# A change to a kernel

A Trainium2 kernel in raw Bass. Each change is traced through the code before it is run; then its result is given, and at the end why.

## The inputs

From the reference program:

~~~python
kernel_name = 'mk_seq_postln_d1_jaxref_r4_8f460c'
~~~

The reference program's inputs, by name, type and shape:

~~~text
L0_attn_x: float32 [1, 4096, 256]
L0_attn_Wd_q_w: float32 [256, 128]
L0_attn_Wd_q_b: float32 [128]
L0_attn_Wu_q_w: float32 [128, 256]
L0_attn_Wu_q_b: float32 [256]
L0_attn_Wq_r_w: float32 [128, 256]
L0_attn_Wq_r_b: float32 [256]
L0_attn_Wk_r_w: float32 [256, 256]
L0_attn_Wk_r_b: float32 [256]
L0_attn_Wd_kv_w: float32 [256, 128]
L0_attn_Wd_kv_b: float32 [128]
L0_attn_Wu_k_w: float32 [128, 256]
L0_attn_Wu_k_b: float32 [256]
L0_attn_Wu_v_w: float32 [128, 256]
L0_attn_Wu_v_b: float32 [256]
L0_attn_Wo_w: float32 [256, 256]
L0_attn_Wo_b: float32 [256]
L0_ffn_weight_int8: int8 [256, 256]
L0_ffn_weight_scale: float32 [256, 1]
L0_ffn_bias: float32 [256]
~~~

## The kernel

This version passes the check below. Parts that the changes do not touch are left out, as marked.

~~~python
import numpy as np
import concourse.bass as bass
from concourse import mybir
from contextlib import ExitStack
S = 4096
D = 256
DQ = 128
H = 16
HD = D // H
EPS = 1e-5
SCALE = 1.0 / float(np.sqrt(np.float32(H + DQ + DQ)))
CH = 512
NCH = S // CH
HALF = S // 2
TH = HALF // 128
NT = 2 * H
PAIRS = NT // 2
KT = S // 128
QB = HALF // CH
BATCHES1 = ((TH, 22), (22, 28), (28, KT))
# ... lines 21 to 92 stand in the diff
Q_SCALE = float(np.float32(SCALE / np.log(2.0) * 2.0 ** 8))
UNIT = 2.0 ** 14
EXP_SCALE = float(np.float32(np.log(2.0) / UNIT))
# ... lines 96 to 98 left out
LEAD = 0.013534166053898067
POLY = [float(np.float32(c / LEAD)) for c in
        (0.50996422, 0.31201605, 0.16661336, -0.0021252)]
V_SCALE = float(np.float32(LEAD / 2))
# ... lines 103 to 115 left out
def build(nc, xT_d, x_d, w_d, bias_d, rows_d, tab_d, sel_d, ident_d, w8_d, out_d,
# ... lines 117 to 126 left out
    with ctx:
        def sb(name, shape, dt):
            return ctx.enter_context(nc.sbuf_tensor(name, shape, dt))
        def sem(name):
            return ctx.enter_context(nc.semaphore(name))
        def dram(name, shape, dt):
            return nc.dram_tensor(name, shape, dt).ap()
# ... lines 134 to 170 left out
        Vh = [sb(f"Vh{p}", [128, KT, 2 * HD], fp32) for p in range(2)]
# ... lines 172 to 181 left out
        small = sb("small", [128, 10], fp32)
        absmax = sb("absmax", [128, 4], fp32)
        xs = sb("xs", [128, 2], fp32)
        flag = sb("flag", [1, 1], int32)
        kmax = sb("kmax", [H, 6], fp32)
        gmax = sb("gmax", [128, H], fp32)
        grest = sb("grest", [H, 128], fp32)
        gpart = sb("gpart", [H, 3, 128], bf16)
        bn = sb("bn", [128, 32, 6], fp32)
# ... lines 191 to 196 stand in the diff
            a = arena[:, at:at + n]
            if dt != fp32:
# ... lines 199 to 211 left out
        V = arena[:, 22 * K1:30 * K1].rearrange("p (h t r) -> p h t r", h=H, r=HD)
        P = arena[:, 0:RING * CH]
# ... lines 214 to 217 left out
        Y = cut(22 * K1, (KT, D))
# ... lines 219 to 228 left out
        def heads_out(half, k, at, n, rows=slice(0, 128)):
# ... lines 230 to 232 left out
        PS = ctx.enter_context(nc.psum_tensor("PS", [128, 8 * CH], fp32))
        def bank(b, n=1):
            return PS[:, b * CH:(b + n) * CH]
# ... lines 236 to 255 left out
        s_v0 = sem("first_values")
# ... lines 257 to 261 left out
        s_ones = sem("ones_made")
# ... lines 263 to 296 left out
        class Attention:
            def __init__(self, tag):
# ... lines 299 to 317 left out
                self.am = sem(f"{tag}quarter_abs_max")
        fast, full = Attention("a_"), Attention("f_")
        b_qk = sem("block_scores")
        b_bits = sem("block_bits")
# ... lines 322 to 327 stand in the diff
        GRP = 8
        STEPS = 8
# ... lines 330 to 336 stand in the diff
                low = 64 * half
                for at, first, n in ((0, 0, 2), (2, 0, 1)):
                    sp.dma_start(Kst[par][low + HD * at:low + HD * (at + n), :],
                                 k_rows[first:first + n, ds(h, 1), :, half * HALF:(half + 1) * HALF]
                                 .rearrange("a h r c -> (a h) r c")).then_inc(s, 16)
                for at, first, n in ((0, 0, 1), (1, 0, 2)):
                    sp.dma_start(Qst[par][low + HD * at:low + HD * (at + n), :],
                                 q_rows[first:first + n, ds(t, 1), :, :]
                                 .rearrange("a h r c -> (a h) r c")).then_inc(s, 16)
        def load_shift(sp, s, t, par):
# ... lines 347 to 352 stand in the diff
        def load_thirds(sp, s, t):
            h = t % H
            def head_rows(src, at, first, n, copies):
                part = src[first:first + n, ds(at, 1), :, :].rearrange("a h r c -> (a h) r c")
                return part if n == copies else part.broadcast_to([copies, HD, part.shape[2]])
            first = 0
            for n in (3, 2, 1):
                sp.dma_start(K3[HD * first:HD * (first + n), :], head_rows(k3_rows, h, 0, n, n)).then_inc(s, 16)
                sp.dma_start(Q3[HD * first:HD * (first + n), :], head_rows(q3_rows, t, 3 - n, 1, n)).then_inc(s, 16)
                first += n
        def store_head(sp, a, t, count, par):
            sp.wait_ge(a.norm, NORM0 + NSTEP * count + 5)
            for j in range(QB):
# ... lines 366 to 378 stand in the diff
            for k, rows in parts:
                sp.dma_start(heads_out(half, k, 0, HALF, rows),
                             o_dram[half, k * 128 + rows.start:k * 128 + rows.stop, :]).then_inc(a.heads[half], 16)
        EVERY, MOST = slice(0, 128), slice(0, 128 - 2 * HD)
        def last_heads(sp, a):
            for par in range(2):
                first = 128 - (2 - par) * HD
                sp.wait_ge(a.norm, NORM0 + NSTEP * (NT - 2 + par) + 5)
                for j in range(QB):
                    sp.dma_start(heads_out(1, 1, j * CH, CH, slice(first, first + HD)),
                                 o_norm[par][32 * j:32 * j + HD, :]).then_inc(a.last, 16)
        def attention_tensor(pe, a):
            def score_block(out, par, kt, j):
                low = 64 * (kt // UPPER)
                at = kt % UPPER * 128
# ... lines 394 to 470 stand in the diff
                                        w[:, W_O + k * D:W_O + (k + 1) * D], start=k == 0, stop=k == 1)
            last.then_inc(s_bo, 1)
        def project_tile(t, out, cs=(0, 1), starts=True, stops=True):
            for c in cs:
                last = nc.tensor.matmul(out, heads_out(t // TH, c, t % TH * 128, 128),
                                        w[:, W_O + c * D:W_O + (c + 1) * D], start=c == 0 and starts, stop=c == 1 and stops)
            return last
        PROJECT = (5, 6, 7)
        def project_half(pe, a, half):
            pe.wait_ge(a.heads[half], 16 * 2)
            for g in range(TH // 2):
# ... lines 482 to 484 left out
                for k in range(2):
                    at = PROJECT[g % len(PROJECT)] * CH + k * D
                    last = project_tile(2 * n + k, PS[:, at:at + D])
                last.then_inc(a.proj, 1)
            pe.wait_ge(a.added, TH // 2 * (half + 1))
        def serial_attention_tensor(pe, a):
            with pe.Fori(0, NT) as t:
                pe.wait_ge(a.stack[0], 7 * 16 * (t + 1))
                pe.wait_ge(a.vh[0], 16 * (t + 1))
                for kt in range(KT):
                    pe.wait_ge(a.exp, 1 + KT * t + kt)
                    for j in range(QB):
                        last = nc.tensor.matmul(bank(j), K3[0:KM, kt * 128:(kt + 1) * 128],
# ... lines 498 to 502 left out
                    for j in range(QB):
                        last = nc.tensor.matmul(PS[32 * j:32 * j + 32, OT * CH:(OT + 1) * CH],
# ... lines 505 to 536 left out
        def add_tiles(dve, a, n, b):
            y2 = Y[:, 2 * n:2 * n + 2, :]
            dve.wait_ge(a.proj, n + 1)
            nc.vector.tensor_tensor(y2, bank(b).rearrange("p (a b) -> p a b", a=2), y2, ALU.add).then_inc(a.added, 1)
# ... lines 541 to 543 left out
        def tile_stats(s, n):
            for t in (2 * n, 2 * n + 1):
                nc.vector.bn_stats(bn[:, t, :], Y[:, t, :]).then_inc(s, 1)
        def tile_moments(s, n):
            for t in (2 * n, 2 * n + 1):
                nc.vector.bn_aggr(mv[:, t, :], bn[:, t, :]).then_inc(s, 1)
# ... lines 550 to 555 left out
        def deviation(s, first, end):
            nc.scalar.activation(rstd[:, first:end], mv[:, first:end, 1], ACT.Sqrt, bias=small[:, 6:7]).then_inc(s, 1)
        def inverse(dve, s, count, first, end):
            nc.vector.reciprocal(rstd[:, first:end], rstd[:, first:end]).then_inc(s, 1)
            dve.wait_ge(s, count + 1)
            nc.vector.scalar_tensor_tensor(out=nmr[:, first:end], in0=mv[:, first:end, 0], scalar=-1.0,
                                           in1=rstd[:, first:end], op0=ALU.mult, op1=ALU.mult).then_inc(s, 1)
        def norm_by_vector(s, tiles):
            for t in tiles:
                nc.vector.tensor_scalar(Y[:, t, :], Y[:, t, :], rstd[:, t:t + 1], nmr[:, t:t + 1],
                                        ALU.mult, ALU.add).then_inc(s, 1)
        def norm_by_scalar(s, tiles):
            for t in tiles:
                nc.scalar.activation(Y[:, t, :], Y[:, t, :], ACT.Identity, bias=nmr[:, t:t + 1],
                                     scale=rstd[:, t:t + 1]).then_inc(s, 1)
        def largest(s, q):
            nc.vector.tensor_reduce(absmax[:, q:q + 1], Y[:, 8 * q:8 * q + 8, :].rearrange("p t n -> p (t n)"),
                                    AX, ALU.max, apply_absolute_value=True).then_inc(s, 1)
# ... lines 574 to 576 left out
        def add_ffn_bias(s, half, first=0, end=TH):
            for t in range(first, end):
                nc.gpsimd.tensor_tensor(Z[half][:, t, :], Y[:, TH * half + t, :], fb, ALU.add).then_inc(s, 1)
        VECTOR_ROUNDS = 7
        def scale_and_round(engine, part, s, done):
            q = qf[:, part * 1024:(part + 1) * 1024]
            engine.tensor_scalar(q, Y[:, 4 * part:4 * part + 4, :].rearrange("p t n -> p (t n)"), xs[:, 1:2], -128.0,
# ... lines 584 to 605 stand in the diff
            sums = turned.rearrange("p (b r) -> p b r", r=32)[:, :, HD]
            nc.vector.reciprocal(sum_inv[:, :], sums).then_inc(a.norm, 1)
            dve.wait_ge(a.norm, base + 3)
            nc.vector.transpose(row_inv.rearrange("p (b r) -> p b r", r=32),
                                sum_inv[:, :].unsqueeze(2).to_broadcast([128, few, 32])).then_inc(a.norm, 1)
            dve.wait_ge(a.out[par], 1 + 16 * QB * i)
            dve.wait_ge(a.norm, base + 4)
            nc.vector.tensor_tensor(o_norm[par], o_raw, row_inv, ALU.mult).then_inc(a.norm, 1)
            nc.vector.scalar_tensor_tensor(out=sums_ok[:, :], in0=sums, scalar=sum_low,
                                           in1=sums_ok[:, :], op0=ALU.is_ge, op1=ALU.mult).then_inc(a.norm, 1)
            dve.wait_ge(a.norm, base + 6)
            nc.vector.scalar_tensor_tensor(out=sums_ok[:, :], in0=sums, scalar=SUM_HIGH,
                                           in1=sums_ok[:, :], op0=ALU.is_le, op1=ALU.mult).then_inc(a.norm, 1)
            dve.wait_ge(a.norm, base + 7)
        def block_bits(dve, n, j):
# ... lines 621 to 686 stand in the diff
            def load_x(c, par):
                sp.dma_start(xT[par], xT_d[:, ds(c * CH, CH)].rearrange("(k p) c -> p k c", k=2)).then_inc(s_x[par], 16)
# ... lines 689 to 737 left out
            for par in range(2):
                for half in range(2):
                    sp.dma_start(Qst[par][64 * half + HK:64 * half + HK + 1, :],
                                 shift[par:par + 1, 0:HALF]).then_inc(fast.stack[par], 16)
            for half in range(2):
                sp.wait_ge(s_shift, half + 1)
                sp.dma_start(m_dram[half, :, :], shift[:, half * HALF:(half + 1) * HALF]).then_inc(s_m, 16)
            sp.wait_ge(s_ev, E0 + KT // 2)
# ... lines 746 to 757 stand in the diff
            sp.wait_ge(s_flag, 1)
            bad = sp.value_load(flag[0:1, 0:1], min_val=0, max_val=1)
            with sp.If(bad == 1):
                for half in range(2):
                    for cc in range(NCH // 2):
                        for m, n in enumerate("kq"):
# ... lines 764 to 805 left out
        def _(pe):
# ... lines 807 to 833 left out
            def make_values(first, end, evacuated):
                for n in range(first, end):
                    pe.wait_ge(s_ev, E0 + evacuated[n - first])
                    for k in range(2):
                        kt = 2 * n + k
                        at = VALUE_BANKS[n] * CH + k * D
                        last = nc.tensor.matmul(PS[:, at:at + D], ctkv[:, kt * 128:(kt + 1) * 128],
                                                w[:, W_UV:W_UV + D], start=True, stop=True)
                    last.then_inc(s_mm, 1)
            def lengths(n, half, first_bank):
                for c in range(NCH // 2):
                    for k in range(2):
                        at = half * HALF + c * CH
                        last = nc.tensor.matmul(PS[0:H, (first_bank + c) * CH:(first_bank + c + 1) * CH], sel[:, k, :],
# ... lines 848 to 866 left out
            make_values(12, 16, (12, 12, 12, 12))
            pe.wait_ge(s_shift, 2)
# ... lines 869 to 878 stand in the diff
                    pe.wait_ge(fast.norm, NORM0 + NSTEP * (NT - 1) + 1)
                if t % 2 == 0:
                    nc.tensor.matmul(bank(t % TH // 2), identb[0:1, :], zero_row[:, :], start=True, stop=False)
                project_tile(t, PS[:, t % TH * D:(t % TH + 1) * D], (0,), starts=False)
            pe.wait_ge(fast.last, 16 * 2 * QB)
            for t in range(TH, KT):
                last = project_tile(t, PS[:, t % TH * D:(t % TH + 1) * D], (1,), stops=t % 2 == 1)
# ... lines 886 to 892 left out
            with pe.If(bad == 1):
                with pe.Fori(0, NT) as t:
                    pe.wait_ge(g_in, 6 * 16 * (t + 1))
                    pe.wait_ge(g_m, 1 + 4 * t)
                    for qt in range(HALF // 128):
                        pe.wait_ge(g_red, 1 + HALF // 128 * t + qt)
                        for c in range(NCH):
                            last = nc.tensor.matmul(bank(c), Q3[0:KR, qt * 128:(qt + 1) * 128],
# ... lines 901 to 947 left out
        def _(act):
# ... lines 949 to 977 left out
            def values_out(first, end):
                for n in range(first, end):
                    act.wait_ge(s_mm, GRP * NCH + n + 1)
                    b = VALUE_BANKS[n]
                    for k in range(2):
                        kt = 2 * n + k
                        last = nc.scalar.activation(
# ... lines 985 to 987 left out
            def shifts(half, first_bank):
                act.wait_ge(s_len, 3 + half)
                act.wait_ge(s_dve, ST0 + STEPS * NCH + 4)
                nc.scalar.activation(shift[:, half * HALF:(half + 1) * HALF],
                                     PS[0:H, first_bank * CH:first_bank * CH + HALF], ACT.Sqrt,
                                     scale=kmax[:, 3:4]).then_inc(s_shift, 1)
            values_out(0, 8)
            nc.scalar.activation(xs[:, 0:1], small[:, 6:7], ACT.Sqrt)
            values_out(8, 12)
            shifts(0, 4)
# ... lines 998 to 1015 stand in the diff
            with act.If(bad == 1):
                nc.scalar.activation(xs[:, 0:1], small[:, 6:7], ACT.Exp)
                serial_attention_scalar(act, full)
                act.wait_ge(full.mv, KT)
                deviation(full.sd, 0, KT)
# ... lines 1021 to 1051 left out
        def _(pool):
            pool.sem_inc(s_rope, RP0)
# ... lines 1054 to 1064 stand in the diff
                    base = RP0 + ROPE * (2 * i + par)
                    for m, n in enumerate("kq"):
                        a, b = A[n][par][0:TURNED, :], B[n][par]
                        pool.wait_ge(s_swap[n][par], 32 * (i + 1))
                        nc.gpsimd.tensor_tensor(b, b, tab[par][:, 1, :], ALU.mult).then_inc(s_rope, 1)
                        nc.gpsimd.tensor_tensor(a, a, tab[par][:, 0, :], ALU.mult).then_inc(s_rope, 1)
                        pool.wait_ge(s_rope, base + 3 * m + 2)
# ... lines 1072 to 1082 stand in the diff
            bad = pool.value_load(flag[0:1, 0:1], min_val=0, max_val=1)
            with pool.If(bad == 1):
                pool.wait_ge(full.y, 16)
                add_out_bias(full.yb)
# ... lines 1087 to 1099 left out
        def _(dve):
# ... lines 1101 to 1104 left out
            for a in (fast, full):
                dve.sem_inc(a.pv, PV0)
                dve.sem_inc(a.qk, QK0)
                dve.sem_inc(a.norm, NORM0)
                for p in range(2):
                    dve.sem_inc(a.out[p], 1)
# ... lines 1111 to 1116 stand in the diff
            nc.vector.tensor_scalar(bias[:, B_KR:B_QR], bias[:, B_KR:B_QR], K_SCALE, None, ALU.mult).then_inc(s_scaled, 1)
            nc.vector.tensor_scalar(bias[:, B_QR:B_UV], bias[:, B_QR:B_UV], Q_SCALE, None, ALU.mult).then_inc(s_scaled, 1)
            dve.wait_ge(s_scaled, 2)
            for n, (b, c) in enumerate(((B_KR, B_UK), (B_QR, B_UQ))):
# ... lines 1121 to 1134 left out
            with dve.Fori(0, NCH // 2) as i:
                for par in range(2):
                    c = 2 * i + par
                    base = ST0 + STEPS * c
# ... lines 1139 to 1154 left out
            base = ST0 + STEPS * NCH
# ... lines 1156 to 1158 left out
            dve.wait_ge(s_dve, base + 2)
            nc.vector.tensor_tensor(kmax[:, 2:3], kmax[:, 0:1], kmax[:, 1:2], ALU.max).then_inc(s_dve, 1)
            dve.wait_ge(s_dve, base + 3)
            nc.vector.tensor_scalar(kmax[:, 3:4], kmax[:, 2:3], FRACTION ** 2 / SHIFT_K ** 2, None, ALU.mult).then_inc(s_dve, 1)
            for half, first in ((0, 4), (1, 0)):
# ... lines 1164 to 1170 stand in the diff
                dve.wait_ge(s_range, 2)
                for n in range(3):
                    nc.vector.tensor_scalar(range_ok[:, n:n + 1], kmax[:, (2, 4, 5)[n]:(2, 4, 5)[n] + 1],
# ... lines 1174 to 1186 left out
            def ffn_weights():
                nc.vector.tensor_tensor(wscaled, w8[:, :, :], fs2, ALU.mult).then_inc(s_wp, 1)
                for n in range(3):
                    dve.wait_ge(s_wp, 2 * n + 1)
                    nc.vector.tensor_copy(wparts[n], wscaled).then_inc(s_wp, 1)
                    if n < 2:
# ... lines 1193 to 1221 stand in the diff
            for g in range(TH // 2 + 2):
                n = TH // 2 + g
                if g < TH // 2:
                    add_tiles(dve, fast, n, g)
                if 1 <= g <= TH // 2:
                    dve.wait_ge(fast.added, n)
                    tile_stats(fast.bn, n - 1)
                if g >= 2:
                    dve.wait_ge(fast.bn, 2 * n - 2)
# ... lines 1231 to 1243 stand in the diff
            with dve.If(bad == 1):
                with dve.Fori(0, 2) as half:
# ... lines 1246 to 1333 left out
def kernel(**inputs):
# ... lines 1335 to 1365 left out
    for name, a in arrays.items():
        given[name + "_dram"] = a = np.ascontiguousarray(a)
        args.append(nc.dram_tensor(name + "_dram", a.shape, mybir.dt.from_np(a.dtype), kind="ExternalInput").ap())
    args.append(nc.dram_tensor("out", (S, D), mybir.dt.float32, kind="ExternalOutput").ap())
# ... lines 1370 to 1372 left out
~~~

## The check

Each version is built for the chip and then run in the instruction-level simulator with its race detector on. The run must end, and the outputs must be finite and agree with the reference within bounds. A version can fail by a data race, a semaphore race, a deadlock, NaN or inf, wrong values, a read of memory that it has not written, or a refusal by the build. The simulator fills memory that was never written with NaN and refuses most reads of bytes that still belong to an earlier tile.

## Change 1, to the kernel above

~~~diff
--- before.py
+++ after.py
@@ -21,72 +21,72 @@
 BATCHES2 = ((0, 12), (12, 22), (22, KT))
 UPPER = KT // 2
 BY_VECTOR = (15, 30, 31)
-ORDER = [(kt, j) for n in range(14) for j in range(QB) for kt in (n, UPPER + n)] + [(14, j) for j in range(QB)]
-assert len(ORDER) == (KT - len(BY_VECTOR)) * QB
-SLOT_BANKS = ((0, 4), (4, 2))
+FIRST_BY_VECTOR = (15,)
+SLOTS, SLOT = 3, 2
 D_BANK, OT = 6, 7
-UNIT_BLOCKS = sum(n for _, n in SLOT_BANKS)
-UNITS = 4
-RING = UNITS * UNIT_BLOCKS
-def make_groups():
-    groups = []
-    for par in range(2):
-        left = list(ORDER)
-        while left:
-            n = SLOT_BANKS[len(groups) % 2][1]
-            groups.append((par, left[:n]))
-            left = left[n:]
-    return groups
-GROUPS = make_groups()
-NG = len(GROUPS)
-CYCLES = 2 * len(BY_VECTOR)
-STEPS_A_CYCLE = NG // CYCLES
-assert NG % 2 == 0 and NG == CYCLES * STEPS_A_CYCLE
-BLOCK_STEPS = (0, 3, 6, 9)
-AHEAD = 2
-def group_place(g):
-    return g // 2 % UNITS * UNIT_BLOCKS + g % 2 * SLOT_BANKS[0][1]
-PLACE = {(par, kt, j): group_place(g) + n for g, (par, blocks) in enumerate(GROUPS) for n, (kt, j) in enumerate(blocks)}
+RING = 24
+def by_vector(t):
+    return BY_VECTOR if t else FIRST_BY_VECTOR
+def head_blocks(t):
+    low, high = ([kt for kt in half if kt not in by_vector(t)] for half in (range(UPPER), range(UPPER, KT)))
+    both = min(len(low), len(high))
+    blocks = [b for n in range(both) for j in range(QB) for b in ((low[n], j), (high[n], j))]
+    return blocks + [(kt, j) for kt in low[both:] + high[both:] for j in range(QB)]
+HEAD_BLOCKS = [head_blocks(t) for t in range(NT)]
+GROUPS = [(t, blocks[n:n + SLOT]) for t, blocks in enumerate(HEAD_BLOCKS) for n in range(0, len(blocks), SLOT)]
+STEPS_ALL = len(GROUPS)
+HEAD_STEP = [next(g for g, (of, _) in enumerate(GROUPS) if of == t) for t in range(NT)] + [STEPS_ALL]
+TILES = [(t, kt) for t in range(NT) for kt in by_vector(t)]
+CYCLES = len(TILES)
+PLACE = {(t, kt, j): (g * SLOT + k) % RING for g, (t, blocks) in enumerate(GROUPS) for k, (kt, j) in enumerate(blocks)}
+PERIOD = (HEAD_STEP[2] - HEAD_STEP[1]) / len(BY_VECTOR)
+SPREAD, BLOCK_PHASE, VALUE_PHASE = 0.9, 1, 0
+HEAD_GAP = 6
+COPY_EARLY = 3
+START = 0
+def block_step(n):
+    c, j = divmod(n, QB)
+    s = START + int(c * PERIOD + j * PERIOD * SPREAD / QB)
+    while s % SLOTS != BLOCK_PHASE:
+        s += 1
+    return s
+BLOCK_STEP = [min(block_step(n), STEPS_ALL - 1) for n in range(QB * CYCLES)]
+assert BLOCK_STEP == sorted(BLOCK_STEP)
 def make_values():
-    ready = []
-    for g, (par, blocks) in enumerate(GROUPS):
-        ready += [(g, par, kt) for kt, j in blocks if [b for b in ORDER if b[0] == kt][-1] == (kt, j)]
-    for c in range(CYCLES):
-        ready.append((STEPS_A_CYCLE * c + 6, c // len(BY_VECTOR), BY_VECTOR[c % len(BY_VECTOR)]))
-    at = [[] for _ in range(NG)]
-    earliest = 3
-    for par in range(2):
-        step = earliest
-        for g, _, kt in sorted(r for r in ready if r[1] == par):
+    at = [[] for _ in range(STEPS_ALL + 1)]
+    step = 0
+    for t in range(NT):
+        first = HEAD_STEP[t]
+        ready = [(first + n // SLOT, kt) for n, (kt, j) in enumerate(HEAD_BLOCKS[t]) if j == QB - 1]
+        for kt in by_vector(t):
+            last = QB * TILES.index((t, kt)) + 2 * QB - 1
+            done = BLOCK_STEP[last] + 5 if last < len(BLOCK_STEP) else STEPS_ALL
+            ready.append((max(done, first + HEAD_GAP + 6), kt))
+        step = max(step, first + HEAD_GAP)
+        for g, kt in sorted(ready):
             step = max(step, g)
-            while step < NG - 1 and (step % 2 == 0 or len(at[step]) == 2):
+            while step < STEPS_ALL and (step % SLOTS != VALUE_PHASE or len(at[step]) == 2):
                 step += 1
-            at[min(step, NG - 1)].append((par, kt))
-        earliest = step + 2
+            at[min(step, STEPS_ALL)].append((t, kt))
+        step += 1
     return at
 VALUES = make_values()
 VALUE_ORDER = [v for at in VALUES for v in at]
-assert [par for par, _ in VALUE_ORDER] == [0] * KT + [1] * KT
-def value_count(par, kt):
-    return VALUE_ORDER.index((par, kt)) + 1
-def group_needs(g):
-    mine = {group_place(g) + n for n in range(len(GROUPS[g][1]))}
-    need = None
-    for back in range(1, 2 * NG):
-        pair, other = divmod(g - back, NG)
-        par, blocks = GROUPS[other]
-        for n, (kt, _) in enumerate(blocks):
-            if group_place(other) + n in mine:
-                mine.discard(group_place(other) + n)
-                count = 2 * KT * pair + value_count(par, kt)
-                need = count if need is None else max(need, count)
-        if not mine:
-            return need
-    raise AssertionError
+assert [t for t, _ in VALUE_ORDER] == [t for t in range(NT) for _ in range(KT)]
+VALUE_COUNT = {v: n + 1 for n, v in enumerate(VALUE_ORDER)}
+VALUES_END = [max(s for s, at in enumerate(VALUES) if any(of == t for of, _ in at)) for t in range(NT)]
+def ring_need(g):
+    before = g - RING // SLOT
+    return max(VALUE_COUNT[GROUPS[before][0], kt] for kt, _ in GROUPS[before][1]) if before >= 0 else 0
+VALUES_FIRST = [min(s for s, at in enumerate(VALUES) if any(of == t for of, _ in at)) for t in range(NT)] + [STEPS_ALL]
+COPY_AFTER = {max(n for n, s in enumerate(BLOCK_STEP) if s <= VALUES_FIRST[t + 1] - COPY_EARLY): t for t in range(NT)}
+assert len(COPY_AFTER) == NT
 HK = 3 * HD
-PROJECT_PAIR = 9
-STATS_PAIR = 10
-NORM_PAIR = 11
+PROJECT_CYCLE = next(c for c in range(CYCLES) if BLOCK_STEP[QB * c + QB - 1] >= HEAD_STEP[TH + 1])
+PROJECT_STEP = {BLOCK_STEP[QB * (PROJECT_CYCLE + n) + QB - 1] + 4: n for n in range(TH)}
+STATS_BLOCK = QB * (PROJECT_CYCLE + TH)
+NORM_BLOCK = STATS_BLOCK + TH + 12
+assert len(PROJECT_STEP) == TH and NORM_BLOCK + TH + 8 < QB * CYCLES
 KR = 6 * HD
 KM = KR + 3
 K_SCALE = 2.0 ** 6
@@ -191,6 +191,7 @@
         mv = sb("mv", [128, 32, 2], fp32)
         rstd = sb("rstd", [128, 32], fp32)
         nmr = sb("nmr", [128, 32], fp32)
+        minus_half = sb("minus_half", [128, TH], fp32)
         arena = sb("arena", [128, 30 * 1024], fp32)
         def cut(at, shape, dt=fp32):
             n = int(np.prod(shape)) // (2 if dt in (bf16, fp16) else 1)
@@ -322,6 +323,9 @@
         b_split = sem("bits_split")
         b_poly = sem("polynomial_step")
         b_exp = sem("vector_exps")
+        p_proj = sem("first_tiles_projected")
+        p_added = sem("first_residuals_added")
+        p_rs = sem("first_inverse_deviations")
         PV0, QK0, NORM0 = 2 * KT, 2, 14
         NSTEP = 7
         EV0, ST0, RP0 = 8, 16, 12
@@ -330,7 +334,6 @@
         ROPE = 6
         E0 = EV0 + GRP * NCH
         VALUE_BANKS = [4, 5, 6, 7, 4, 5, 6, 7, 0, 1, 2, 3, 4, 5, 6, 7]
-        PER_PAIR = CYCLES * QB
         def load_stack(sp, s, t, par):
             h = t % H
             for half in range(2):
@@ -347,6 +350,9 @@
             for half in range(2):
                 sp.dma_start(Qst[par][64 * half + HK:64 * half + HK + 1, :], m_rows[ds(t, 1), :]).then_inc(s, 16)
         STACK_INC = 10 * 16
+        NOT_FIRST = [kt for kt in BY_VECTOR if kt not in FIRST_BY_VECTOR]
+        assert NOT_FIRST == list(range(KT - len(NOT_FIRST), KT))
+        ONES_ALL = 3 + len(by_vector(0)) + len(by_vector(1)) + 1
         def load_values(sp, s, t, par):
             sp.dma_start(Vh[par][:, :, 0:HD],
                          v_dram[ds(t % H, 1), :, :].rearrange("a p (t r) -> (a p) t r", r=HD)).then_inc(s, 16)
@@ -366,13 +372,13 @@
                 sp.dma_start(o_rows[ds(t, 1), :, j * CH:(j + 1) * CH].rearrange("a r c -> (a r) c"),
                              o_norm[par][32 * j:32 * j + HD, :]).then_inc(a.out[par], 16)
         def attention_sync(sp, a, first, end):
-            with sp.Fori(first, end) as i:
-                for par in range(2):
-                    sp.wait_ge(a.qk, QK0 + NG * i + NG // 2 * (par + 1))
-                    load_stack(sp, a.stack[par], 2 * i + 2 + par, par)
-                    load_shift(sp, a.stack[par], 2 * i + 2 + par, par)
-                    store_head(sp, a, 2 * i + par, 2 * i + par, par)
-                    load_values(sp, a.vh[par], 2 * i + 2 + par, par)
+            for t in range(first, end):
+                par = t % 2
+                sp.wait_ge(a.qk, QK0 + HEAD_STEP[t + 1])
+                load_stack(sp, a.stack[par], t + 2, par)
+                load_shift(sp, a.stack[par], t + 2, par)
+                store_head(sp, a, t, t, par)
+                load_values(sp, a.vh[par], t + 2, par)
         def load_heads(sp, a, half, parts):
             for par in range(2):
                 sp.wait_ge(a.out[par], 1 + 16 * QB * (PAIRS // 2 if half == 0 else PAIRS - 1))
@@ -394,77 +400,61 @@
                 return nc.tensor.matmul(out, Kst[par][low:low + HK + 1, at:at + 128],
                                         Qst[par][low:low + HK + 1, j * CH:(j + 1) * CH], start=True, stop=True)
             def scores(g):
-                par, blocks = GROUPS[g]
+                t, blocks = GROUPS[g]
+                if g == HEAD_STEP[t]:
+                    pe.wait_ge(a.stack[t % 2], STACK_INC * (t // 2 + 1))
                 for k, (kt, j) in enumerate(blocks):
-                    last = score_block(bank(SLOT_BANKS[g % 2][0] + k), par, kt, j)
+                    last = score_block(bank(g % SLOTS * SLOT + k), t % 2, kt, j)
                 last.then_inc(a.qk, 1)
-            def block(n, par, kt, j):
-                pe.wait_ge(b_bits, n)
-                score_block(bank(D_BANK), par, kt, j).then_inc(b_qk, 1)
-            def cycle_block(i, c, j):
-                after, of = divmod(c + AHEAD, CYCLES)
-                par = of // len(BY_VECTOR)
-                if of % len(BY_VECTOR) == 0 and j == 0:
-                    pe.wait_ge(a.stack[par], STACK_INC * (i + after + 1))
-                block(PER_PAIR * i + QB * (c + AHEAD) + j, par, BY_VECTOR[of % len(BY_VECTOR)], j)
-            def values(i, par, kt):
-                if VALUE_ORDER.index((par, kt)) == KT * par:
-                    pe.wait_ge(a.vh[par], 16 * (i + 1))
-                    pe.wait_ge(a.norm, NORM0 + NSTEP * (2 * i + par) - NSTEP + 1)
-                vector = kt in BY_VECTOR
+            def block(n):
+                c, j = divmod(n, QB)
+                t, kt = TILES[c]
+                if j == 0 and kt == by_vector(t)[0]:
+                    pe.wait_ge(a.stack[t % 2], STACK_INC * (t // 2 + 1))
+                if j == 0 and PROJECT_CYCLE < c <= PROJECT_CYCLE + TH:
+                    pe.wait_ge(p_added, c - PROJECT_CYCLE)
+                if n:
+                    pe.wait_ge(b_bits, n)
+                score_block(bank(D_BANK), t % 2, kt, j).then_inc(b_qk, 1)
+            def values(t, kt):
+                first, last_kt = VALUE_ORDER[KT * t][1], VALUE_ORDER[KT * t + KT - 1][1]
+                if kt == first:
+                    pe.wait_ge(a.vh[t % 2], 16 * (t // 2 + 1))
+                    if t:
+                        pe.wait_ge(a.norm, NORM0 + NSTEP * (t - 1) + 1)
+                    if t == 2:
+                        pe.wait_ge(s_ones, ONES_ALL)
+                vector = kt in by_vector(t)
                 if vector:
-                    c = BY_VECTOR.index(kt) + par * len(BY_VECTOR)
-                    pe.wait_ge(b_exp, CYCLES * i + c + 1)
-                first, last_kt = VALUE_ORDER[KT * par][1], VALUE_ORDER[KT * par + KT - 1][1]
+                    c = TILES.index((t, kt))
+                    pe.wait_ge(b_exp, c + 1)
                 for j in range(QB):
-                    at = None if vector else PLACE[par, kt, j]
+                    at = None if vector else PLACE[t, kt, j]
                     moving = poly[c % 2][:, j * CH:(j + 1) * CH] if vector else P[:, at * CH:(at + 1) * CH]
                     last = nc.tensor.matmul(PS[32 * j:32 * j + 32, OT * CH:(OT + 1) * CH],
-                                            Vh[par][:, kt, :], moving, start=kt == first, stop=kt == last_kt)
+                                            Vh[t % 2][:, kt, :], moving, start=kt == first, stop=kt == last_kt)
                 last.then_inc(a.pv, 1)
-            def project_step(n):
-                pe.wait_ge(b_bits, PER_PAIR * PROJECT_PAIR + QB * AHEAD + 3 * n + 1)
-                for k in range(2):
-                    last = project_tile(2 * n + k, PS[:, D_BANK * CH + k * D:D_BANK * CH + (k + 1) * D])
-                last.then_inc(a.proj, 1)
-            def pair(i, more=True, project=False):
-                for s in range(NG):
-                    c, at = divmod(s, STEPS_A_CYCLE)
-                    pe.wait_ge(a.exp, NG * i + s + 1)
-                    if s + 2 < NG:
-                        scores(s + 2)
-                    elif more:
-                        scores(s + 2 - NG)
-                    if at in BLOCK_STEPS and (more or c + AHEAD < CYCLES):
-                        n = QB * c + BLOCK_STEPS.index(at)
-                        if project and n and (n - 1) % 3 == 0:
-                            pe.wait_ge(a.added, (n - 1) // 3 + 1)
-                        cycle_block(i, c, BLOCK_STEPS.index(at))
-                    if project and at - 1 in BLOCK_STEPS:
-                        n = QB * c + BLOCK_STEPS.index(at - 1)
-                        if n % 3 == 0:
-                            if n == 0:
-                                pe.wait_ge(a.heads[0], 16 * 2)
-                                pe.wait_ge(a.yb, KT)
-                            project_step(n // 3)
-                    for par, kt in VALUES[s]:
-                        values(i, par, kt)
-            pe.wait_ge(a.stack[0], STACK_INC)
-            scores(0)
-            scores(1)
-            for n in range(QB * AHEAD):
-                kt, j = BY_VECTOR[n // QB], n % QB
+            def project_first(n):
                 if n == 0:
-                    score_block(bank(D_BANK), 0, kt, j).then_inc(b_qk, 1)
-                else:
-                    block(n, 0, kt, j)
+                    pe.wait_ge(a.heads[0], 16 * 2)
+                    pe.wait_ge(a.yb, KT)
+                pe.wait_ge(b_bits, QB * (PROJECT_CYCLE + n + 1))
+                project_tile(n, PS[:, D_BANK * CH:D_BANK * CH + D]).then_inc(p_proj, 1)
             bias_out()
-            with nc.Fori(0, PROJECT_PAIR, engines=(pe.engine,), hint_back_edge=True) as i:
-                pair(i)
-            pair(PROJECT_PAIR, project=True)
-            with nc.Fori(PROJECT_PAIR + 1, PAIRS - 1, engines=(pe.engine,), hint_back_edge=True) as i:
-                pair(i)
-            pair(PAIRS - 1, more=False)
+            for g in range(SLOTS):
+                scores(g)
+            for s in range(STEPS_ALL + 1):
+                if s < STEPS_ALL:
+                    pe.wait_ge(a.exp, s + 1)
+                if s + SLOTS < STEPS_ALL:
+                    scores(s + SLOTS)
+                for n, at in enumerate(BLOCK_STEP):
+                    if at == s:
+                        block(n)
+                if s in PROJECT_STEP:
+                    project_first(PROJECT_STEP[s])
+                for t, kt in VALUES[s]:
+                    values(t, kt)
         def bias_out():
             for k in range(2):
                 last = nc.tensor.matmul(PS[:, OT * CH:OT * CH + D], bv_wide[:, k, :],
@@ -584,22 +574,24 @@
                                  ALU.mult, ALU.max).then_inc(s, 1)
             engine.wait_ge(s, done + 1)
             engine.tensor_scalar(q, q, 127.0, MAGIC, ALU.min, ALU.add).then_inc(s, 1)
-        def attention_scalar(act, a, first, end):
-            with act.Fori(first, end) as i:
-                waited = -2 * KT
-                for g in range(NG):
-                    need = group_needs(g)
-                    act.wait_ge(a.qk, QK0 + NG * i + g + 1)
-                    if need > waited:
-                        act.wait_ge(a.pv, PV0 + 2 * KT * i + need)
-                        waited = need
-                    k, at = len(GROUPS[g][1]), group_place(g)
-                    nc.scalar.activation(P[:, at * CH:(at + k) * CH], bank(SLOT_BANKS[g % 2][0], k),
-                                         ACT.Exp, scale=EXP_SCALE).then_inc(a.exp, 1)
+        def attention_scalar(act, a):
+            waited = 0
+            for g, (t, blocks) in enumerate(GROUPS):
+                if ring_need(g) > waited:
+                    waited = ring_need(g)
+                    act.wait_ge(a.pv, PV0 + waited)
+                act.wait_ge(a.qk, QK0 + g + 1)
+                k, at = len(blocks), g * SLOT % RING
+                nc.scalar.activation(P[:, at * CH:(at + k) * CH], bank(g % SLOTS * SLOT, k),
+                                     ACT.Exp, scale=EXP_SCALE).then_inc(a.exp, 1)
         def norm(dve, a, count, i, par):
-            base = NORM0 + NSTEP * count
+            norm_copy(dve, a, count)
+            norm_rest(dve, a, count, i, par)
+        def norm_copy(dve, a, count):
             dve.wait_ge(a.pv, PV0 + KT * count + KT)
             nc.vector.tensor_copy(o_raw, bank(OT)).then_inc(a.norm, 1)
+        def norm_rest(dve, a, count, i, par):
+            base = NORM0 + NSTEP * count
             dve.wait_ge(a.norm, base + 1)
             nc.vector.transpose(turned, o_raw).then_inc(a.norm, 1)
             dve.wait_ge(a.norm, base + 2)
@@ -621,66 +613,57 @@
             dve.wait_ge(b_qk, n + 1)
             nc.vector.tensor_scalar(bits[:, j * CH:(j + 1) * CH].bitcast(int32), bank(D_BANK), LOWEST, TO_BITS,
                                     ALU.max, ALU.mult).then_inc(b_bits, 1)
-        def split_bits(dve, n):
+        def split_bits(dve, n, between=None):
             dve.wait_ge(b_bits, QB * (n + 1))
-            dve.wait_ge(b_exp, n)
+            if n:
+                dve.wait_ge(b_exp, n)
             nc.vector.tensor_scalar(mantissa.bitcast(int32), bits.bitcast(int32), 0x007FFFFF, 0x3F800000,
                                     ALU.bitwise_and, ALU.bitwise_or).then_inc(b_split, 1)
+            if between is not None:
+                between()
             nc.vector.tensor_scalar(power.bitcast(int32), bits.bitcast(int32), 0x7F800000, 0x40000000,
                                     ALU.bitwise_and, ALU.bitwise_xor).then_inc(b_split, 1)
-        def poly_step(dve, n, c, j, used=None):
+        def poly_step(dve, a, c, j):
             t = poly[c % 2]
             if j == 0:
-                dve.wait_ge(b_split, 2 * (n + 1))
-                if used is not None:
-                    dve.wait_ge(fast.pv, used)
+                dve.wait_ge(b_split, 2 * (c + 1))
+                if c >= 2:
+                    dve.wait_ge(a.pv, PV0 + VALUE_COUNT[TILES[c - 2]])
                 nc.vector.scalar_tensor_tensor(out=t, in0=mantissa, scalar=POLY[3], in1=mantissa,
                                                op0=ALU.add, op1=ALU.mult).then_inc(b_poly, 1)
             else:
-                dve.wait_ge(b_poly, 3 * n + j)
+                dve.wait_ge(b_poly, 3 * c + j)
                 last = nc.vector.scalar_tensor_tensor(out=t, in0=t, scalar=POLY[3 - j],
                                                       in1=power if j == 3 else mantissa,
                                                       op0=ALU.add, op1=ALU.mult)
                 last.then_inc(b_exp if j == 3 else b_poly, 1)
-        def attention_vector(dve, a, first, end, hooks={}, more=True):
-            def pair(i, more=True, hooks={}):
-                for c in range(CYCLES):
-                    loads = more or c + AHEAD < CYCLES
-                    works = more or c + AHEAD - 1 < CYCLES
-                    n = CYCLES * i + c + AHEAD - 1
-                    of = (c + AHEAD - 1) % CYCLES
-                    before = (c + AHEAD - 3) % CYCLES
-                    used = PV0 + 2 * KT * (i + (c + AHEAD - 3) // CYCLES) + value_count(
-                        before // len(BY_VECTOR), BY_VECTOR[before % len(BY_VECTOR)])
-                    for j in range(QB):
-                        if loads:
-                            if j == 0:
-                                dve.wait_ge(b_split, 2 * (n + 1))
-                            block_bits(dve, QB * (n + 1) + j, j)
-                        if works:
-                            poly_step(dve, n, of, j, used)
-                        if QB * c + j in hooks:
-                            hooks[QB * c + j]()
-                    if loads:
-                        split_bits(dve, n + 1)
-                    if c == CYCLES // 2 - 1:
-                        norm(dve, a, 2 * i, i, 0)
-                norm(dve, a, 2 * i + 1, i, 1)
-            if end - first == 1:
-                pair(first, more, hooks)
-            else:
-                with dve.Fori(first, end) as i:
-                    pair(i)
-        def vector_begins(dve):
-            for n in range(AHEAD):
-                if n:
-                    dve.wait_ge(b_split, 2 * n)
+        def attention_vector(dve, a, hooks):
+            copied = None
+            for c in range(CYCLES):
                 for j in range(QB):
-                    block_bits(dve, QB * n + j, j)
-                if n:
-                    for j in range(QB):
-                        poly_step(dve, n - 1, n - 1, j)
-                split_bits(dve, n)
+                    n = QB * c + j
+                    if j == 0 and c:
+                        dve.wait_ge(b_split, 2 * c)
+                    block_bits(dve, n, j)
+                    if copied is not None:
+                        norm_rest(dve, a, copied, copied // 2, copied % 2)
+                        copied = None
+                    if c:
+                        poly_step(dve, a, c - 1, j)
+                    if n in COPY_AFTER:
+                        copied = COPY_AFTER[n]
+                        norm_copy(dve, a, copied)
+                    if n in hooks:
+                        hooks[n]()
+                first = c - PROJECT_CYCLE
+                split_bits(dve, c, (lambda: add_first(dve, first)) if 0 <= first < TH else None)
+            if copied is not None:
+                norm_rest(dve, a, copied, copied // 2, copied % 2)
+            for j in range(QB):
+                poly_step(dve, a, CYCLES - 1, j)
+        def add_first(dve, n):
+            dve.wait_ge(p_proj, n + 1)
+            nc.vector.tensor_tensor(Y[:, n, :], PS[:, D_BANK * CH:D_BANK * CH + D], Y[:, n, :], ALU.add).then_inc(p_added, 1)
         block_ = ctx.enter_context(nc.Block())
         @block_.sync
         def _(sp):
@@ -746,12 +729,12 @@
             sp.dma_start(v_dram.rearrange("h p n -> p h n"), V.rearrange("p h t r -> p h (t r)")).then_inc(s_vout, 16)
             sp.wait_ge(s_m, 16 * 2)
             sp.wait_ge(s_vout, 16)
-            sp.wait_ge(s_v0, 2)
+            sp.wait_ge(s_v0, 3)
             sp.dma_start(Y, x_d.rearrange("(t p) n -> p t n", p=128)).then_inc(fast.y, 16)
-            attention_sync(sp, fast, 0, PAIRS // 2)
+            attention_sync(sp, fast, 0, H)
             load_heads(sp, fast, 0, ((0, EVERY), (1, EVERY)))
-            attention_sync(sp, fast, PAIRS // 2, PAIRS - 1)
-            sp.wait_ge(b_exp, CYCLES * PAIRS)
+            attention_sync(sp, fast, H, NT - 2)
+            sp.wait_ge(b_exp, CYCLES)
             load_heads(sp, fast, 1, ((0, EVERY), (1, MOST)))
             last_heads(sp, fast)
             sp.wait_ge(fast.last, 16 * 2 * QB)
@@ -869,10 +852,10 @@
             pe.wait_ge(s_range, 2)
             pe.wait_ge(s_ev, E0 + 16)
             pe.wait_ge(s_rows_in, 64)
-            pe.wait_ge(s_v0, 2)
+            pe.wait_ge(s_v0, 3)
             pe.wait_ge(s_sums, 1)
             attention_tensor(pe, fast)
-            pe.wait_ge(fast.exp, NG * PAIRS)
+            pe.wait_ge(fast.exp, STEPS_ALL)
             pe.wait_ge(fast.heads[1], 16 * 2)
             for t in range(TH, KT):
                 if t == KT - 2:
@@ -998,18 +981,14 @@
             shifts(1, 0)
             values_out(12, KT // 2)
             nc.scalar.activation(xs[:, 0:1], small[:, 6:7], ACT.Exp)
-            attention_scalar(act, fast, 0, STATS_PAIR + 1)
-            act.wait_ge(fast.mv, TH)
-            deviation(fast.sd, 0, TH)
-            nc.scalar.activation(xs[:, 0:1], small[:, 6:7], ACT.Exp)
-            attention_scalar(act, fast, STATS_PAIR + 1, PAIRS)
+            attention_scalar(act, fast)
             nc.scalar.activation(xs[:, 0:1], small[:, 6:7], ACT.Sqrt)
             for b, (first, end) in enumerate(BATCHES1):
                 act.wait_ge(fast.mv, end)
                 deviation(fast.sd, first, end)
                 if b != 1:
                     n = min(b, 1)
-                    act.wait_ge(fast.rs, 2 * n + 4)
+                    act.wait_ge(fast.rs, 2 * n + 2)
                     norm_by_scalar(e_fin, range(*BATCHES1[n]))
             act.wait_ge(s_flag, 1)
             bad = act.value_load(flag[0:1, 0:1], min_val=0, max_val=1)
@@ -1054,11 +1033,12 @@
             nc.gpsimd.memset(shift_row, SHIFT_K).then_inc(s_row, 1)
             for p in range(2):
                 nc.gpsimd.memset(Vh[p][:, :, HD:2 * HD], 1.0).then_inc(s_ones, 1)
-            pool.wait_ge(s_ones, 2)
+            nc.gpsimd.memset(minus_half[:, :], -0.5).then_inc(s_ones, 1)
+            pool.wait_ge(s_ones, 3)
             for p in range(2):
-                for kt in BY_VECTOR:
+                for kt in by_vector(p):
                     nc.gpsimd.memset(Vh[p][:, kt, HD:2 * HD], V_SCALE).then_inc(s_ones, 1)
-            pool.wait_ge(s_ones, 2 + 2 * len(BY_VECTOR))
+            pool.wait_ge(s_ones, ONES_ALL - 1)
             with pool.Fori(0, NCH // 2) as i:
                 for par in range(2):
                     pool.wait_ge(s_tab[par], 16 * (i + 1))
@@ -1072,11 +1052,24 @@
                         nc.gpsimd.tensor_tensor(a, a, b, ALU.add).then_inc(s_rope, 1)
             pool.wait_ge(s_rope, RP0 + ROPE * NCH)
             pool.wait_ge(s_ev, E0 + KT // 2)
-            for par in range(2):
-                nc.gpsimd.tensor_copy(Vh[par][:, :, 0:HD], V[:, par, :, :]).then_inc(s_v0, 1)
+            few_kt = KT - len(NOT_FIRST)
+            nc.gpsimd.tensor_copy(Vh[0][:, 0:few_kt, 0:HD], V[:, 0, 0:few_kt, :]).then_inc(s_v0, 1)
+            nc.gpsimd.tensor_scalar(Vh[0][:, few_kt:, 0:HD], V[:, 0, few_kt:, :], 1.0 / V_SCALE, None,
+                                    ALU.mult).then_inc(s_v0, 1)
+            nc.gpsimd.tensor_copy(Vh[1][:, :, 0:HD], V[:, 1, :, :]).then_inc(s_v0, 1)
             pool.wait_ge(s_bo2, 1)
             pool.wait_ge(fast.y, 16)
             add_out_bias(fast.yb)
+            pool.wait_ge(fast.pv, PV0 + KT)
+            nc.gpsimd.memset(Vh[0][:, KT - len(NOT_FIRST):, HD:2 * HD], V_SCALE).then_inc(s_ones, 1)
+            pool.wait_ge(fast.mv, TH)
+            nc.gpsimd.tensor_scalar(nmr[:, 0:TH], mv[:, 0:TH, 1], EPS, None, ALU.add).then_inc(p_rs, 1)
+            pool.wait_ge(p_rs, 1)
+            nc.gpsimd.tensor_tensor(rstd[:, 0:TH], nmr[:, 0:TH], minus_half[:, 0:TH], ALU.pow).then_inc(p_rs, 1)
+            pool.wait_ge(p_rs, 2)
+            nc.gpsimd.tensor_tensor(nmr[:, 0:TH], mv[:, 0:TH, 0], rstd[:, 0:TH], ALU.mult).then_inc(p_rs, 1)
+            pool.wait_ge(p_rs, 3)
+            nc.gpsimd.tensor_scalar(nmr[:, 0:TH], nmr[:, 0:TH], -1.0, None, ALU.mult).then_inc(p_rs, 1)
             pool.wait_ge(fast.z, TH)
             add_ffn_bias(fast.zb, 0)
             pool.wait_ge(s_flag, 1)
@@ -1111,6 +1104,8 @@
             for p in range(2):
                 dve.sem_inc(fast.vh[p], 16)
             dve.sem_inc(full.exp, 1)
+            dve.sem_inc(fast.proj, TH // 2)
+            dve.sem_inc(fast.added, TH // 2)
             for s in (g_out, g_m, g_red, t_out, t_step):
                 dve.sem_inc(s, 1)
             dve.wait_ge(s_w, 48)
@@ -1164,7 +1159,6 @@
                 dve.wait_ge(s_shift, half + 1)
                 nc.vector.reduce_max(kmax[:, 4 + half:5 + half], PS[0:H, first * CH:first * CH + HALF], AX).then_inc(s_range, 1)
             nc.vector.memset(sums_ok[:, :], 1.0).then_inc(s_sums, 1)
-            vector_begins(dve)
             dve.wait_ge(s_bo, 1)
             nc.vector.tensor_tensor(bo, PS[:, OT * CH:OT * CH + D], bo, ALU.add).then_inc(s_bo2, 1)
             def check_range():
@@ -1193,29 +1187,24 @@
                         dve.wait_ge(s_wp, 2 * n + 2)
                         nc.vector.tensor_tensor(wscaled, wscaled, wparts[n], ALU.subtract).then_inc(s_wp, 1)
             def first_stats(n):
-                if n < 8:
-                    tile_stats(fast.bn, n)
-                if n > 0:
-                    dve.wait_ge(fast.bn, 2 * n)
-                    tile_moments(fast.mv, n - 1)
+                if n < TH:
+                    nc.vector.bn_stats(bn[:, n, :], Y[:, n, :]).then_inc(fast.bn, 1)
+                if n:
+                    dve.wait_ge(fast.bn, n)
+                    nc.vector.bn_aggr(mv[:, n - 1, :], bn[:, n - 1, :]).then_inc(fast.mv, 1)
             def first_norms(n):
                 if n == 0:
-                    dve.wait_ge(fast.sd, 1)
-                    inverse(dve, fast.rs, 0, 0, TH)
-                    dve.wait_ge(fast.rs, 2)
-                if n < 8:
-                    norm_by_vector(fast.z, (2 * n, 2 * n + 1))
-                else:
-                    dve.wait_ge(fast.z, TH)
-                    largest(fast.am, n - 8)
-            attention_vector(dve, fast, 0, PROJECT_PAIR)
-            adds = {3 * n: lambda n=n: add_tiles(dve, fast, n, D_BANK) for n in range(8)}
-            attention_vector(dve, fast, PROJECT_PAIR, STATS_PAIR, {**adds, 22: check_range, 23: ffn_weights})
-            dve.wait_ge(fast.added, TH // 2)
-            attention_vector(dve, fast, STATS_PAIR, NORM_PAIR, {n: lambda n=n: first_stats(n) for n in range(9)})
-            attention_vector(dve, fast, NORM_PAIR, NORM_PAIR + 1, {2 * n + 2: lambda n=n: first_norms(n) for n in range(10)})
-            attention_vector(dve, fast, NORM_PAIR + 1, PAIRS - 1)
-            attention_vector(dve, fast, PAIRS - 1, PAIRS, more=False)
+                    dve.wait_ge(p_rs, 4)
+                norm_by_vector(fast.z, (n,))
+            def first_largest(q):
+                dve.wait_ge(fast.z, 8 * q + 8)
+                largest(fast.am, q)
+            hooks = {STATS_BLOCK + n: lambda n=n: first_stats(n) for n in range(TH + 1)}
+            hooks.update({NORM_BLOCK + n: lambda n=n: first_norms(n) for n in range(TH)})
+            hooks.update({NORM_BLOCK + TH + 4 * q: lambda q=q: first_largest(q) for q in range(2)})
+            hooks.update({40: check_range, 50: ffn_weights})
+            attention_vector(dve, fast, hooks)
+            norm(dve, fast, NT - 1, (NT - 1) // 2, (NT - 1) % 2)
             nc.vector.tensor_reduce(small[:, 0:1], sums_ok[:, :], AX, ALU.min).then_inc(s_bad, 1)
             dve.wait_ge(s_bad, 1)
             nc.vector.tensor_scalar(small[:, 1:2], small[:, 0:1], -1.0, 1.0, ALU.mult, ALU.add).then_inc(s_bad, 1)
@@ -1231,13 +1220,13 @@
                     tile_moments(fast.mv, n - 2)
                 for b, (first, end) in enumerate(BATCHES1):
                     if 2 * n == end + 4:
-                        dve.wait_ge(fast.sd, b + 2)
-                        inverse(dve, fast.rs, 2 * b + 2, first, end)
+                        dve.wait_ge(fast.sd, b + 1)
+                        inverse(dve, fast.rs, 2 * b, first, end)
             dve.wait_ge(s_count, 1)
             nc.vector.tensor_scalar(flag[:, :], PS[0:1, 0:1], 1.0, None, ALU.min).then_inc(s_flag, 1)
-            dve.wait_ge(fast.sd, 4)
-            inverse(dve, fast.rs, 6, *BATCHES1[2])
-            dve.wait_ge(fast.rs, 8)
+            dve.wait_ge(fast.sd, 3)
+            inverse(dve, fast.rs, 4, *BATCHES1[2])
+            dve.wait_ge(fast.rs, 6)
             norm_by_vector(e_zv, range(*BATCHES1[2]))
             dve.wait_ge(s_flag, 1)
             bad = dve.value_load(flag[0:1, 0:1], min_val=0, max_val=1)
~~~

### Trace

1. The diff, hunk by hunk.
- Top: 3 slots of 2 banks (0-5), RING 24, per-head groups; new tables BLOCK_STEP, COPY_AFTER, PROJECT_STEP; `make_values` rewritten, so VALUES has new contents.
- New tile `minus_half`; semaphores p_proj, p_added, p_rs; `ONES_ALL`.
- Sync: heads unrolled; s_v0 waited at 3.
- Tensor: straight-line steps, `block`, `values`, `project_first` into bank 6; `bias_out` issued first.
- Scalar: one unrolled exp loop; the first deviation is gone.
- Vector: `norm` split into `norm_copy` and `norm_rest`; new `attention_vector`; `add_first`.
- Pool: ones counts, Vh[0] rescale, late memset, inverse deviation through ALU.pow.
- Tail: fast.sd and fast.rs counts each drop; fast.proj and fast.added get 8 from Vector.

2. Sizes. Head 0 excludes only kt 15: 15 low, 16 high, so 15*8+4 = 124 blocks, 62 groups. Other heads: 15 low, 14 high, 116 blocks, 58 groups. STEPS_ALL = 62+31*58 = 1860. HEAD_STEP[t] = 58t+4 for t>=1. CYCLES = 1+31*3 = 94, hence 376 vector blocks. PERIOD = 19.33. Every group has 2 blocks, so `g * SLOT % RING` never splits across the ring end.

3. Stack reuse. The load for t+2 waits `a.qk` at QK0+58t+62. The last vector block of head t (cycle 3t, j=3) is issued near step 58t+14, well before the scores that give that count. The Trainium skill's TensorE page says matmuls start and complete in program order, so the operand reads are covered. Head t's first vector block is near step 58t-38 and needs a stack load released at qk step 58t-54. No cycle.

4. Start. Can `values` of head 0 overwrite bank 7 before Vector reads `bo` from it? First values are at step 6. BLOCK_STEP begins 1, 4, 10. Block 1 at step 4 waits `b_bits` 1, which `block_bits` 0 gives after the `bo` add on the same strict FIFO queue. Closed.

5. Ones. s_ones counts 2+1 = 3, then 1+3 = 7 = ONES_ALL-1, then 8 after the late memset. That memset waits `fast.pv` PV0+32, so head 0's reads are over; `pe.wait_ge(s_ones, ONES_ALL)` at t=2 guards the next. The load of head 2's values writes only columns 0:HD. s_v0 has three increments and both waits say 3. Closed.

6. Projection. PROJECT_CYCLE: cycle 50's last block is at 979, cycle 51's at 1000, and HEAD_STEP[17] = 990, so it is 51. The project step is 1004, and block 208 is at 1006. Since a step issues blocks before projections, could block 4(c+1) land on the project step and wait `p_added` for ever? The unrounded gap is 6.28 steps, which rounds to 6 or 9, always above 4. `add_first` runs inside `split_bits` of the same cycle after all four bits reads, so bank 6 is handed over cleanly. Closed.

7. Polynomial reuse. Poly c waits for tile c-2. For c=3t, Vector waits near block step 58t+19, with PE free to run to the block after next, near 58t+28. Tile 3t-2 becomes ready at 58t+16 and behind kt 2 and 18 is placed by about 58t+21. It closes by some seven steps.

8. Counts downstream. fast.bn and fast.mv get 16 from the single-tile hooks. fast.sd now starts with batch 0 at 1; `inverse` uses counts 0, 2, 4; Scalar waits rs 2 and 4, Vector 6. fast.added begins at 8, matching `dve.wait_ge(fast.added, n)` with n = 9 after the first add. p_rs runs 1 to 4 and first_norms waits 4. The printed Pool operands are all SBUF. Whether Pool takes ALU.pow with two tensors, the Trainium skill does not say.

9. The copy hooks, middle trip. `COPY_AFTER` maps the last block with step <= VALUES_FIRST[t+1]-3 to head t. Values sit at steps 0 mod 3 and blocks at 1 mod 3, so head t's last values step is at most VALUES_FIRST[t+1]-3. Any later block falls after it, so PE reaches head t's values without bits that Vector has yet to make. For t=10, the last tile's polynomial (cycle 30) is finished in cycle 31, near step 58*10+32, while the copy is near 58*10+66. Closed for middle heads.

10. The copy hooks, last trip. The comprehension runs `for t in range(NT)`, and VALUES_FIRST ends with `+ [STEPS_ALL]`, so t=31 uses 1860-3 = 1857. BLOCK_STEP[375] is about 93*19.33+13.05 = 1811, rounded to at most 1813, below 1857. So COPY_AFTER[375] = 31. Head 30 uses VALUES_FIRST[31] = 1809, limit 1806, and gets an earlier block; the 32 keys stay distinct and `len(COPY_AFTER) == NT` holds.

11. Does Vector have all it needs at n=375? In cycle 93, j=3, it does `block_bits`, then `poly_step(dve, a, 92, 3)`, then `norm_copy(dve, a, 31)`. That waits `a.pv` at PV0+32*31+32 = PV0+1024, i.e. all 1024 value increments. Tile (31, 31) is TILES[93]; its `values` waits `pe.wait_ge(b_exp, 94)`. The 94th b_exp comes from `poly_step(dve, a, CYCLES - 1, j)` with j=3, which stands after the loop, behind `norm_copy`; even `split_bits` of cycle 93 is behind it.

12. Can another increment fill the gap? fast.pv gets `dve.sem_inc(a.pv, PV0)` once and one per `values` call. Tile 93 has last = 379, outside BLOCK_STEP, so it is placed no earlier than step 1860; at most 1023 increments exist without it. b_exp is raised only by `poly_step`. So Vector waits for PE's last values and PE waits for Vector's last polynomial: a cycle on every schedule.

13. The call after `attention_vector`, `norm(dve, fast, NT - 1, ...)`, would also repeat head 31's normalisation, which confirms that head 31 entered the table in excess. It is never reached.

14. Weighing: the stack, bank and projection hand-overs close. ALU.pow on Pool is an open legality point without evidence against it. The cycle at vector block 375 is certain, so the forecast is a deadlock near the end of the fast attention.

Verdict before the run: it deadlocks (chance of passing: 3 in 100).

### Result

The version deadlocked.

~~~text
DeadlockException: Deadlock detected!
simulate(): machine quiescent with 34 timeline(s) still parked — deadlock:
  core 0 I-12359: parked on SemWait { wait: SyncWait { sync_type: semaphore, id: 221, ant_name: Some("vector_exps"), wait_mode: sem_ge_imm, wait_value: Some(94), wait_reg: None }, receive_overhead_ns: 29 }
  core 0 I-17815: parked on SemWait { wait: SyncWait { sync_type: semaphore, id: 187, ant_name: Some("a_tile_moments"), wait_mode: sem_ge_imm, wait_value: Some(22), wait_reg: None }, receive_overhead_ns: 8 }
[cut]
~~~

## Trying a fix

Steps 10 to 12 found this: `vector_exps` at 94 is the wait of `values(31, 31)`, while Vector is parked in head 31's `norm_copy`. Scalar's `a_tile_moments` at 22 starves behind Vector. `COPY_AFTER` must stop at head 30; the closing `norm` already serves head 31.

~~~diff
--- before.py
+++ after.py
@@ -80,6 +80,6 @@
     return max(VALUE_COUNT[GROUPS[before][0], kt] for kt, _ in GROUPS[before][1]) if before >= 0 else 0
 VALUES_FIRST = [min(s for s, at in enumerate(VALUES) if any(of == t for of, _ in at)) for t in range(NT)] + [STEPS_ALL]
-COPY_AFTER = {max(n for n, s in enumerate(BLOCK_STEP) if s <= VALUES_FIRST[t + 1] - COPY_EARLY): t for t in range(NT)}
-assert len(COPY_AFTER) == NT
+COPY_AFTER = {max(n for n, s in enumerate(BLOCK_STEP) if s <= VALUES_FIRST[t + 1] - COPY_EARLY): t for t in range(NT - 1)}
+assert len(COPY_AFTER) == NT - 1
 HK = 3 * HD
 PROJECT_CYCLE = next(c for c in range(CYCLES) if BLOCK_STEP[QB * c + QB - 1] >= HEAD_STEP[TH + 1])
~~~

Head 30 is copied after block 373 and its rest runs at 374, so `copied` is None when the loop ends. The last polynomial then gives `b_exp` 94, PE finishes, and `norm` for head 31 runs once, leaving `fast.norm` counts as the waits expect. The residual risk is a race or wrong value in the tail or the left-out lines that the deadlock hid. Chance of passing: 85 in 100.

The patched version passed the check.

The pass confirms that the fast attention and tail now end within the bounds; it was not run on a chip. This cures the fault and gives up only head 31's entry. The cause says "`vector_exps` at 94 is the wait of `values(31, 31)`", but Sync's `sp.wait_ge(b_exp, CYCLES)` asks for 94 too, and the message names no engine. Tying `a_tile_moments` to `fast.mv` is likely, as its declaration is left out. No other printed place needs mending.

## Why change 1 failed

The rule comes from the code: a wait cannot stand ahead, on its own engine, of work that it needs, whether directly or, as here, through another engine. Before the change, `norm(dve, a, 2 * i + 1, i, 1)` stood after the loop over the cycles, behind the pair's last polynomial, so program order protected head 31. A chip would hang too; the Trainium skill's page on hangs names an unsatisfiable set of semaphore waits as a cause.

The trace in hindsight. The forecast was right, and steps 10 to 12 decided it. Step 9 misplaces one number: "the copy is near 58*10+66". `VALUES_FIRST[11]` is 648, the limit is 645, and block 133 stands at 643, that is 58*10+63; the conclusion holds. Step 7 tests only c = 3t, so the other tiles stayed unexamined; the patched version keeps those waits and completes. The same pass shows that the build and simulator accept Pool's two-tensor `ALU.pow`, left open in step 8; on a chip it is not run. The second normalisation of step 13 is absent from the patched version.

To carry over. When work is hooked into an unrolled pipeline by a table, trace the last entry: check that its wait does not need a result that the same engine produces only in the code after the loop, and that the epilogue does not already handle that entry.
